# A change to a kernel

A Trainium2 kernel in raw Bass. Each change is traced through the code before it is run; then its result is given, and at the end why.

## The inputs

From the reference program:

~~~python
kernel_name = 'mk_recurrent_d1_jaxref_r8_78caa7'
~~~

The reference program's inputs, by name, type and shape:

~~~text
L0_attn_hidden_states: float32 [2, 1024, 512]
L0_attn_in_proj_w: float32 [10304, 512]
L0_attn_conv_weight: float32 [6144, 4]
L0_attn_conv_bias: float32 [6144]
L0_attn_dt_bias: float32 [64]
L0_attn_A_log: float32 [64]
L0_attn_D: float32 [64]
L0_attn_norm_weight: float32 [4096]
L0_attn_out_proj_w: float32 [512, 4096]
L0_ffn_lora_A: float32 [8, 16, 512]
L0_ffn_lora_B: float32 [8, 512, 16]
L0_ffn_W: float32 [512, 512]
L0_ffn_bias: float32 [512]
L0_ffn_lora_weights: float32 [8]
~~~

## The kernel

This version passes the check below. Parts that the changes do not touch are left out, as marked.

~~~python
from contextlib import ExitStack
import concourse.bass as bass
from concourse import mybir
F32 = mybir.dt.float32
F32R = mybir.dt.float32r
ALU = mybir.AluOpType
ACT = mybir.ActivationFunctionType
P = 128
BATCH, SEQ, DM = 2, 1024, 512
HEADS, HD, NS, GROUPS, TAPS = 64, 64, 128, 8, 4
INNER = HEADS * HD
GC = INNER // GROUPS
GH = HEADS // GROUPS
CONV = INNER + 2 * GROUPS * NS
KT = DM // P
XT = GC // P
MT = XT + 2
BLK = 512
NCH = SEQ // P
CPB = BLK // P
NBLK = SEQ // BLK
# ... lines 22 to 26 left out
NB = GROUPS * NBLK * BATCH
N = NB * CPB
TOK = BATCH * NCH
LAG = 4
DRAIN = 2
STEPS = TOK + LAG
TURN = N // 2 - NCH + 1
class Waits:
    def __init__(self, engine):
        self.engine, self.passed = engine, {}
    def wait_ge(self, sem, n):
        if n > self.passed.get(sem.name, 0):
            self.passed[sem.name] = n
            self.engine.wait_ge(sem, n)
def batch(i):
    return i // (NCH * GROUPS)
def group(i):
    return i // NCH
def inner(i):
# ... lines 46 to 51 stand in the diff
    return (1, 0, 3, 2, 5, 4) if nb == NB // 2 else tuple(range(MT))
def conv_no(nb, m):
    return nb * MT + tile_order(nb).index(m)
# ... lines 55 to 57 left out
def conv_late(i):
    nb, r = i // CPB + 1, i % CPB
    return nb * MT + 2 * r if r < CPB - 1 and nb < NB else None
# ... lines 61 to 63 left out
    nb, at = divmod(k, MT)
    m = tile_order(nb)[at]
    g, blk = nb // NBLK % GROUPS, nb % NBLK
# ... lines 67 to 70 left out
def heads_bc(ap, n=HD):
    return ap.unsqueeze(2).to_broadcast([P, GH, n])
def by_head(ap):
    return ap.rearrange("p (h c) -> p h c", h=GH)
def build(nc, hidden, w_in_t, conv_w, conv_b, dt_bias, a_log, d_skip, norm_w, w_out_t,
          lora_a, lora_b_t, w_ffn_t, ffn_bias, lora_w, out):
    ctx = ExitStack()
    with ctx:
        def sb(name, shape, dt=F32):
            return ctx.enter_context(nc.sbuf_tensor(name, shape, dt))
# ... lines 81 to 85 left out
        rows_d = nc.dram_tensor("rows_d", [BATCH, NCH, HEADS, P], F32).ap()
# ... lines 87 to 92 left out
        wgate_hi = sb("wgate_hi", [P, KT, GC], F32R)
        wgate_lo = sb("wgate_lo", [P, KT, GC], F32R)
# ... lines 95 to 97 left out
        xc = [sb(f"xc{i}", [P, MT, BLK]) for i in range(2)]
        tails = sb("tails", [P, MT, TAPS - 1])
        edge = sb("edge", [P, MT, TAPS - 1])
        edge_in = sb("edge_in", [P, MT, TAPS - 1])
# ... lines 102 to 114 stand in the diff
        prefix_dt = sb("prefix_dt", [P, NCH, P])
        total_bc = sb("total_bc", [P, NCH * HEADS])
# ... lines 117 to 119 left out
        ones = sb("ones", [P, 1])
# ... lines 121 to 130 left out
        mean_square = sb("mean_square", [P, 2])
        rstd_col = sb("rstd_col", [P, 2])
        half = sb("half", [P, 1])
        eps = sb("eps", [P, 1])
        eye = eye8[:, 0, :]
# ... lines 136 to 144 stand in the diff
            nega mm_dt z absz e u negc lnu ru cru dt da dexp zero ecopy estart dstart pfx mm_pt pt
            st_decays10 st_decays11 st_decays00 st_decays01 st_totals10 st_totals11 st_totals00 st_totals01
            st_prefix0 st_prefix1 landed_totals0 landed_totals1
            landed_stage0 landed_stage1 scaled hi_dt lo_dt hi_cx lo_cx hi_cbc lo_cbc hi_gate lo_gate
            hi_out lo_out
# ... lines 150 to 157 stand in the diff
        landed_prefix = [sem(f"landed_prefix{c}") for c in range(NCH)]
        landed_stage = [S["landed_stage0"], S["landed_stage1"]]
        landed_decay = [S["landed_decay0"], S["landed_decay1"], S["landed_decay2"]]
        ffn_st = [S["ffn_st0"], S["ffn_st1"]]
# ... lines 162 to 165 left out
        landed_rows = [S["landed_rows0"], S["landed_rows1"]]
# ... lines 167 to 170 left out
        lora_a_sb, lora_b_sb, lora_bs_sb, bias_sb = (scratch[:, i * DM:(i + 1) * DM] for i in range(4))
# ... lines 172 to 176 left out
        def staged(at, cols):
# ... lines 178 to 186 stand in the diff
            return slice(c * P, (c + 1) * P)
        def block_cols(c):
            return chunk_cols(c % CPB)
# ... lines 190 to 205 left out
        def _(e):
# ... lines 207 to 236 left out
            def rate(q, part):
                if part == 4:
                    rate_store(q)
                if part == 5:
                    rate_totals(q)
# ... lines 242 to 247 left out
            def fetch_conv_bc(g):
# ... lines 249 to 251 left out
                for i in range(2):
                    e.dma_start(staged(1, 2 * NS)[:, :, i * NS:(i + 1) * NS],
                                in_cols(2 * INNER + (i * GROUPS + g % GROUPS) * NS, NS)).then_inc(landed_stage[1], 16)
            def fetch_gate(g):
                if g == 0:
                    w.wait_ge(S["hi_cx"], KT)
                    w.wait_ge(S["lo_cx"], KT)
                else:
                    w.wait_ge(S["hi_out"], XT * g)
# ... lines 261 to 268 stand in the diff
                b, c = batch(i), i % NCH
                w.wait_ge(S["mm_in"], i - 2)
# ... lines 271 to 275 left out
                g = group(i) % GROUPS
# ... lines 277 to 290 stand in the diff
                    w.wait_ge(S["dstart"], 2)
# ... lines 292 to 353 left out
            for i in range(N + DRAIN):
# ... lines 355 to 369 left out
                if i < N:
                    g, at = divmod(i, NCH)
                    left = BATCH * GROUPS - 1 - g
# ... lines 373 to 381 stand in the diff
                    if i - TURN + 1 < NCH:
                        next_fetch(i - TURN + 1)
                    reload_prefix(i)
                if f is not None:
                    if f < NCH:
# ... lines 387 to 393 stand in the diff
                w.wait_ge(st_decays[b, j], 16)
                w.wait_ge(st_totals[b, j], 16)
                w.wait_ge(st_rows[b, j], 16)
            for j in range(NBLK):
                w.wait_ge(st_prefix[j], 16)
                w.wait_ge(ffn_st[j], 16 * NCH)
        @block.scalar
        def _(e):
            w = Waits(e)
# ... lines 403 to 414 stand in the diff
                else:
                    w.wait_ge(landed_stage[1], 48 * g)
                    w.wait_ge(S["mm_conv"], (2 * g - 1) * MT + XT)
# ... lines 418 to 452 left out
            def rate(q, part):
# ... lines 454 to 481 left out
                elif part == 5:
# ... lines 483 to 486 left out
                    e.activation(prefix_dt[:, j * CPB:(j + 1) * CPB, :],
# ... lines 488 to 499 stand in the diff
            for dst, src in [(dtb_sb[0:HEADS, :], dt_bias), (dtb_sb[HEADS:P, :], dt_bias),
                             (nega_sb[0:HEADS, :], a_log), (nega_sb[HEADS:P, :], a_log),
# ... lines 502 to 504 left out
            for s in range(STEPS):
# ... lines 506 to 516 left out
                if s >= LAG:
# ... lines 518 to 524 stand in the diff
                if 3 <= s < 3 + KT:
# ... lines 526 to 528 left out
                if s >= 14:
                    conv(s - 14)
# ... lines 531 to 549 stand in the diff
                    if m == 0:
                        w.wait_ge(S["mm_pt"], 2)
# ... lines 552 to 583 stand in the diff
                        for t in range(XT):
                            tile = g % GROUPS * XT + t
                            e.activation(staged(0, DM)[:, t, :], staged(0, DM)[:, t, :], ACT.Copy,
                                         scale=normw_sb[:, tile:tile + 1]).then_inc(S["scaled"], 1)
                    if at == 2 and left:
                        split_conv_x(g + 1, range(KT))
                    if at == 4 and left:
# ... lines 591 to 602 stand in the diff
            def stats_of(t):
                b, c = token(t)
                src = out_sum[:, c, :] if t < TOK else next_x[:, :]
                if t < TOK:
                    w.wait_ge(landed_x[c], 16 * (t // NCH + 1))
                else:
                    w.wait_ge(S["landed_next"], 16 * (c + 1))
                e.bn_stats(stats[:, c % 2, :], src).then_inc(S["stat"], 1)
                w.wait_ge(S["stat"], t + 1)
                w.wait_ge(S["norm"], t - NCH + 1)
                e.bn_aggr(mean_var[:, c, :], stats[:, c % 2, :]).then_inc(S["mv"], 1)
                w.wait_ge(S["mv"], t + 1)
                e.tensor_scalar(rstd[:, c:c + 1], mean_var[:, c, 1:2], EPS, None, ALU.add).then_inc(S["var"], 1)
            def norm_apply(t):
                b, c = token(t)
                buf = out_sum[:, c, :] if t < TOK else next_x[:, :]
                w.wait_ge(S["rstd"], t + 1)
                e.tensor_scalar(buf, buf, mean_var[:, c, 0:1], rstd[:, c:c + 1], ALU.subtract,
                                ALU.mult).then_inc(S["norm"], 1)
# ... lines 622 to 633 stand in the diff
            def taps(k):
                nb, m, blk, tile = tile_of(k)
                ps, acc = ps_conv[k % 2], xc[nb % 2][:, m, :]
# ... lines 637 to 678 left out
            for s in range(STEPS):
# ... lines 680 to 694 left out
                if s == 3:
# ... lines 696 to 698 left out
                    e.tensor_scalar(nega_sb[:, :], nega_sb[:, :], -1.0, None, ALU.mult).then_inc(S["nega"], 1)
                if 2 <= s <= TOK + 1:
                    norm_lo(s - 2)
                if s >= LAG:
# ... lines 703 to 709 stand in the diff
                        rate(q, part_of(q, n))
                if s > 14:
                    taps(s - 15)
# ... lines 713 to 731 stand in the diff
                        w.wait_ge(landed_totals[c // CPB], 16)
# ... lines 733 to 745 stand in the diff
                    w.wait_ge(S["sdec"], decayed(m - 1) if m > 0 else 0)
# ... lines 747 to 779 stand in the diff
                    w.wait_ge(S["rstd2"], u + 1)
                    if group(u) % GROUPS == 0:
                        if batch(u) > 0:
                            w.wait_ge(S["stored"], 16 * (u % NCH + 1))
                        e.tensor_scalar(acc, ps_out[:, :], scale, None, ALU.mult).then_inc(S["osum"], 1)
# ... lines 785 to 790 stand in the diff
                    e.tensor_tensor(ynt_lo[:, :, :], turns(ps_y), ynt_hi[:, :, :].bitcast(F32),
# ... lines 792 to 807 stand in the diff
        def _(e):
            w = Waits(e)
# ... lines 810 to 819 stand in the diff
                    split_lo(wconv_lo[:, :, 0:GC], staged(0 if g == 0 else 1, GC), wconv_hi[:, :, 0:GC], [t], S["lo_cx"])
# ... lines 821 to 842 left out
            def norm_rstd(t):
                c = token(t)[1]
                w.wait_ge(S["var"], t + 1)
                w.wait_ge(S["half"], 1)
                e.tensor_tensor(rstd[:, c:c + 1], rstd[:, c:c + 1], half[:, :], ALU.pow).then_inc(S["rstd"], 1)
# ... lines 848 to 869 left out
            for s in range(STEPS):
# ... lines 871 to 882 left out
                    split_conv_x(0, [s - 3])
# ... lines 884 to 890 stand in the diff
                if 0 <= m < N:
                    nb, gi = m // CPB, group(m) % GROUPS
# ... lines 893 to 912 stand in the diff
                        if bm == 0:
                            w.wait_ge(S["pt"], 3 + (cm + 1) // CPB)
# ... lines 915 to 932 stand in the diff
                if i < N:
                    g, at = divmod(i, NCH)
                    left = BATCH * GROUPS - 1 - g
                    if at == 0:
                        edges(g)
                    if at == 1:
# ... lines 939 to 948 stand in the diff
                        fin_add(f)
# ... lines 950 to 952 left out
        def _(e):
            w = Waits(e)
            def passes(ps, a, b, n, second, third, done):
                (a_hi, a_lo), (b_hi_, b_lo_) = a, b
                for t in range(n):
                    e.matmul(ps, a_hi(t), b_hi_(t), start=t == 0, stop=False)
                second()
                for t in range(n):
                    e.matmul(ps, a_lo(t), b_hi_(t), start=False, stop=False)
                third()
                for t in range(n - 1):
                    e.matmul(ps, a_hi(t), b_lo_(t), start=False, stop=False)
                e.matmul(ps, a_hi(n - 1), b_lo_(n - 1), start=False, stop=True).then_inc(done, 1)
            def xn_cols(cols):
                return lambda t: xn_hi[:, t, cols], lambda t: xn_lo[:, t, cols]
            def weights(hi, lo, cols):
                return lambda t: hi[:, t, cols], lambda t: lo[:, t, cols]
# ... lines 970 to 982 stand in the diff
            def conv(k):
                nb, m, blk, tile = tile_of(k)
# ... lines 985 to 998 left out
            def rate(q, part):
                b, j = RATES[q]
                if part == 0:
                    ready = (0 if b == 1 else NCH) + (j + 1) * CPB
                    w.wait_ge(S["hi_dt"], KT)
                    w.wait_ge(S["hi"], ready)
                    w.wait_ge(S["z"], q)
                    passes(ps_out[:, :], weights(wout_hi, wout_lo, slice(0, P)),
                           xn_cols(slice(j * BLK, (j + 1) * BLK)), KT,
                           lambda: w.wait_ge(S["lo_dt"], KT), lambda: w.wait_ge(S["lo"], ready), S["mm_dt"])
                elif part == 5:
                    ds = rate_rooms(q)[3]
# ... lines 1011 to 1017 stand in the diff
            for s in range(STEPS):
# ... lines 1019 to 1027 left out
                if 3 <= s < 3 + TOK:
# ... lines 1029 to 1033 left out
                    passes((ps_y if t % 2 == 0 else ps_gate)[:, :], xn_cols(chunk_cols(c)),
                           weights(wgate_hi, wgate_lo, slice(0, GC)), KT,
                           lambda: w.wait_ge(S["lo"], t + 1), lambda: w.wait_ge(S["ffn_lo"], KT), S["mm_ffn"])
# ... lines 1037 to 1039 left out
                if s >= 14:
                    w.wait_ge(S["ffn_wl"], KT)
# ... lines 1042 to 1080 stand in the diff
                    w.wait_ge(S["osum"], u)
                    w.wait_ge(S["hi2"], u + 1)
                    w.wait_ge(S["hi_out"], XT * (gu + 1))
                    passes(ps_out[:, :], (lambda t: ynt_hi[:, t, :], lambda t: ynt_lo[:, t, :]),
                           weights(wout_hi, wout_lo, slice(0, DM)), XT,
# ... lines 1086 to 1136 stand in the diff
    import numpy as np
# ... lines 1138 to 1166 left out
~~~

## The check

Each version is built for the chip and then run in the instruction-level simulator with its race detector on. The run must end, and the outputs must be finite and agree with the reference within bounds. A version can fail by a data race, a semaphore race, a deadlock, NaN or inf, wrong values, a read of memory that it has not written, or a refusal by the build. The simulator fills memory that was never written with NaN and refuses most reads of bytes that still belong to an earlier tile.

## Change 1, to the kernel above

~~~diff
--- before.py
+++ after.py
@@ -46,6 +46,8 @@
     return (NCH - 1) * (i // NCH) + min(i % NCH, NCH - 2) + 1
 def later(i):
     return (NCH - 1) * (i // NCH) + i % NCH
+def gated(i):
+    return range(0, CPB) if i == 0 else range(i + CPB - 1, min(i + CPB, N))
 def decayed(i):
     return (NCH - 2) * (i // NCH) + min(i % NCH, NCH - 3) + 1
 def tile_order(nb):
@@ -102,13 +104,13 @@
         decay = [sb(f"decay{i}", [P, GH * P]) for i in range(3)]
         dtx = [sb(f"dtx{i}", [P, GC]) for i in range(2)]
         skip = sb("skip", [P, GC])
-        xw = [sb(f"xw{i}", [P, GC]) for i in range(2)]
-        b_tok = [sb(f"b_tok{i}", [P, NS]) for i in range(2)]
-        ycs = sb("ycs", [P, GC])
+        xw = sb("xw", [P, GC])
+        b_tok = sb("b_tok", [P, NS])
+        last = sb("last", [P, GH, 1])
         square = sb("square", [P, GC])
         square_sum = sb("square_sum", [P, P])
-        sgate = [sb(f"sgate{i}", [P, XT, 2 * P]) for i in range(2)]
-        prefix_bc = [sb(f"prefix_bc{i}", [P, GC]) for i in range(2)]
+        sgate = sb("sgate", [P, CPB, CPB, P])
+        cpre = [sb(f"cpre{i}", [P, GH, P]) for i in range(2)]
         ynt_hi = sb("ynt_hi", [P, XT, P], F32R)
         ynt_lo = sb("ynt_lo", [P, XT, P], F32R)
         state = [sb(f"state{i}", [NS, GC]) for i in range(2)]
@@ -136,9 +138,9 @@
         def bank(name):
             return ctx.enter_context(nc.psum_tensor(name, [P, 512], F32))
         ps_conv = [bank(f"ps_conv{i}") for i in range(2)]
-        turned_x, ps_cs = bank("turned_x"), bank("ps_cs")
+        turned_x, ps_g = bank("turned_x"), bank("ps_g")
         ps_gate, ps_out, ps_y, ps_s = bank("ps_gate"), bank("ps_out"), bank("ps_y"), bank("ps_s")
-        turned = [turned_x, ps_cs]
+        turned = [turned_x, ps_g]
         S = {name: sem(name) for name in """
             lora_par par eye loraw lora_b stat mv var half rstd norm turn_x hi lo
             wffn landed_ffn landed_dt mm_ffn ffn_wl ffn_wh ffn_lo biased ffn_act ffn_st0 ffn_st1
@@ -150,8 +152,8 @@
             mm_conv tap0 tail edge_in edge_sum taps silu
             landed_decay0 landed_decay1 landed_decay2
             landed_rows0 landed_rows1 st_rows10 st_rows11 st_rows00 st_rows01
-            mm_t dtx scan xw mm_bt b_tok mm_g M skip mm_gate sgate mm_cs mm_in mm_u
-            cs base y state sdec square sum1 sum2 mm_ssq var2 rstd2 yg hi2 lo2 mm_out osum
+            mm_t dtx scan last xw mm_bt b_tok mm_g M skip cpre mm_gate sgate mm_in mm_u
+            y state sdec square sum1 sum2 mm_ssq var2 rstd2 yg hi2 lo2 mm_out osum
             landed_io landed_next fin1 fin2 stored
             """.split()}
         landed_x = [sem(f"landed_x{c}") for c in range(NCH)]
@@ -178,9 +180,13 @@
             return stage[at][:, 0:KT * cols].rearrange("p (t c) -> p t c", t=KT)
         def token(t):
             return (1 - t // NCH, t % NCH) if t < TOK else (1, t - TOK)
-        ffn_out = [g[:, 0:2, :].rearrange("p t i -> p (t i)") for g in sgate]
+        ffn_out = [sgate[:, i, :, :].rearrange("p t i -> p (t i)") for i in range(2)]
         def gate_ready(k):
-            return TOK if k < N // 2 else TOK + min(NCH, 2 * (k // 2 - N // 4) + 2)
+            return TOK if k < N // 2 else TOK + min(NCH, CPB * (k // CPB - N // 2 // CPB + 1))
+        def gate_slot(k):
+            return sgate[:, k % CPB, :, :] if k // CPB % 2 == 0 else sgate[:, :, k % CPB, :]
+        def gate_of(m):
+            return sgate[:, :, m % CPB, :] if m // CPB % 2 == 0 else sgate[:, m % CPB, :, :]
         def turns(ps):
             return ps[:, :].rearrange("p (t c) -> p t c", t=KT)
         def chunk_cols(c):
@@ -261,8 +267,8 @@
                     w.wait_ge(S["lo_out"], XT * g)
                 e.dma_start(staged(0, GC), in_cols(g % GROUPS * GC, GC)).then_inc(landed_stage[0], 16)
             def fetch_out(g):
-                w.wait_ge(S["hi_gate"], KT * (g + 1))
-                w.wait_ge(S["lo_gate"], KT * (g + 1))
+                w.wait_ge(S["hi_gate"], XT * (g + 1))
+                w.wait_ge(S["lo_gate"], XT * (g + 1))
                 e.dma_start(staged(0, DM), w_out_t[g % GROUPS * GC:(g % GROUPS + 1) * GC, :].rearrange(
                     "(t p) c -> p t c", p=P)).then_inc(landed_stage[0], 16)
             def fetch_decays(i):
@@ -277,14 +283,12 @@
                 e.dma_start(decay[i % 3][:, :], decays_d[b, c, g * GH:(g + 1) * GH, :].rearrange(
                     "h i -> (h i)").partition_broadcast(P)).then_inc(landed_decay[i % 3], 16)
             def fetch_rows(i):
-                b, c, k = batch(i), i % NCH, later(i) - 1
-                w.wait_ge(S["cs"], k - 1)
+                b, c, k, g = batch(i), i % NCH, later(i) - 1, group(i) % GROUPS
+                w.wait_ge(S["mm_in"], i - 1)
                 w.wait_ge(st_rows[b, c // CPB], 16)
-                pairs = rows_d[b, c, group(i) % GROUPS * GH:(group(i) % GROUPS + 1) * GH, :].rearrange(
-                    "(t two) i -> two t i", two=2)
-                for half_no in range(2):
-                    e.dma_start(prefix_bc[k % 2][half_no * HD:(half_no + 1) * HD, :].rearrange("p (t i) -> p t i", t=XT),
-                                pairs[half_no].partition_broadcast(HD)).then_inc(landed_rows[k % 2], 16)
+                e.dma_start(cpre[k % 2][:, :, :].rearrange("p h i -> p (h i)"),
+                            rows_d[b, c, g * GH:(g + 1) * GH, :].rearrange("h i -> (h i)").partition_broadcast(P)
+                            ).then_inc(landed_rows[k % 2], 16)
             def next_fetch(c):
                 if c == 0:
                     w.wait_ge(S["mm_pt"], 2)
@@ -373,9 +377,8 @@
                     if at == 0:
                         fetch_out(g)
                     if at == 2 and left:
+                        fetch_gate(g + 1)
                         fetch_conv_bc(g + 1)
-                    if at == 3 and left:
-                        fetch_gate(g + 1)
                     if at == 4 and left > 1:
                         fetch_conv_x(g + 2)
                 if 0 <= i - TURN < NCH:
@@ -387,7 +390,7 @@
                         fetch_x_again(f)
                     else:
                         store(f)
-                if i == 2:
+                if i == 3:
                     rate(3, 5)
             w.wait_ge(S["stored"], 16 * TOK)
             for b, j in RATES:
@@ -403,12 +406,14 @@
             def split_hi(hi, raw, tiles, done):
                 for t in tiles:
                     e.activation(hi[:, t, :], raw[:, t, :], ACT.Copy).then_inc(done, 1)
-            def split_gate(g):
+            def split_gate(g, tiles):
                 w.wait_ge(landed_stage[0], 32 + 32 * g)
-                w.wait_ge(S["mm_gate"], 2 * NCH * g)
                 if g == 0:
                     w.wait_ge(S["mm_ffn"], KT + TOK)
-                split_hi(wgate_hi, staged(0, GC), range(KT), S["hi_gate"])
+                for t in tiles:
+                    w.wait_ge(S["mm_gate"], NCH * g - CPB + t + 1 if g > 0 else 0)
+                    e.activation(wgate_hi[:, :, chunk_cols(t)], staged(0, GC)[:, :, chunk_cols(t)],
+                                 ACT.Copy).then_inc(S["hi_gate"], 1)
             def split_conv_x(g, tiles):
                 if g == 0:
                     w.wait_ge(landed_stage[0], 16)
@@ -488,12 +493,12 @@
                                  ps_s[:, :].rearrange("p (c i) -> p c i", i=P), ACT.Copy).then_inc(S["pt"], 1)
             def norm_hi(t):
                 b, c = token(t)
-                ps = turned[t % 2 if t < TOK else 1]
+                ps = turned[t % 2 if t < TOK else 0]
                 w.wait_ge(S["turn_x"], t + 1)
                 if NCH <= t < TOK:
                     w.wait_ge(S["mm_dt"], 1 + c // CPB)
                 if t >= TOK:
-                    w.wait_ge(S["mm_gate"], 2 * (N // 2 - NCH + 2 * (c // 2) + 2))
+                    w.wait_ge(S["mm_gate"], N // 2 - NCH + (c // CPB + 1) * CPB)
                     w.wait_ge(S["mm_conv"], (NB // 2 - NBLK + 1 + c // CPB) * MT)
                 e.activation(xn_hi[:, :, chunk_cols(c)], turns(ps), ACT.Copy).then_inc(S["hi"], 1)
             e.dma_start(loraw_sb[:, :], lora_w).then_inc(S["lora_par"], 16)
@@ -518,7 +523,7 @@
                     t = s - LAG
                     w.wait_ge(S["biased"], t + 1)
                     w.wait_ge(ffn_st[t % 2], 16 * (t // 2))
-                    e.activation(ffn_out[t % 2], ycs[:, :], ACT.Silu).then_inc(S["ffn_act"], 1)
+                    e.activation(ffn_out[t % 2], skip[:, :], ACT.Silu).then_inc(S["ffn_act"], 1)
                 for q, n in rate_part(s):
                     if q < 3 or n == 0:
                         rate(q, part_of(q, n))
@@ -531,19 +536,31 @@
                     if s > 14:
                         silu(s - 15)
             silu(MT - 1)
-            split_gate(0)
+            split_gate(0, range(XT))
             for i in range(N + DRAIN):
-                m = i - 1
+                m, u = i - 1, i - DRAIN
                 g, at = divmod(i, NCH)
                 left = BATCH * GROUPS - 1 - g
                 if 0 <= m < N and conv_late(m) is not None:
                     conv(conv_late(m))
+                if u >= 0:
+                    w.wait_ge(S["mm_ssq"], u + 1)
+                    w.wait_ge(S["M"], min(i, N))
+                    w.wait_ge(S["rstd2"], u - 1)
+                    w.wait_ge(S["half"], 2)
+                    e.activation(mean_square[:, u % 2:u % 2 + 1], ps_g[:, 2 * P:2 * P + 1], ACT.Identity, bias=eps[:, :],
+                                 scale=1.0 / GC).then_inc(S["var2"], 1)
+                if 0 <= m < N and conv_late(m) is not None:
                     silu(conv_late(m))
                 if i < N and at == 1:
                     w.wait_ge(S["scaled"], XT * (g + 1))
                     w.wait_ge(S["mm_dt"], len(RATES))
                     w.wait_ge(S["mm_out"], NCH * g)
                     split_hi(wout_hi, staged(0, DM), range(XT), S["hi_out"])
+                if i < N and at < NCH - 1:
+                    w.wait_ge(S["mm_bt"], inner(i))
+                    w.wait_ge(S["mm_u"], inner(i) - 1)
+                    e.activation(b_tok[:, :], ps_g[:, 0:P], ACT.Copy).then_inc(S["b_tok"], 1)
                 if 0 <= m < N:
                     w.wait_ge(S["y"], m + 1)
                     w.wait_ge(S["sum2"], m)
@@ -552,32 +569,28 @@
                         w.wait_ge(S["dstart"], 2)
                         w.wait_ge(st_rows[1, 1], 16)
                     e.activation(square[:, :], ps_y[:, :], ACT.Square).then_inc(S["square"], 1)
+                if 0 <= i - TURN < NCH:
+                    norm_hi(TOK + i - TURN)
                 if i < N and conv_early(i) is not None:
                     conv(conv_early(i))
                 if 0 <= m < N:
                     w.wait_ge(S["yg"], m + 1)
                     w.wait_ge(S["mm_out"], m)
                     e.activation(ynt_hi[:, :, :], turns(ps_y), ACT.Copy).then_inc(S["hi2"], 1)
-                for k in ([0, 1] if i == 0 else [i + 1] if i + 1 < N else []):
-                    w.wait_ge(S["mm_gate"], 2 * k + 2)
-                    w.wait_ge(S["yg"], k // 2 * 2 - 2)
-                    w.wait_ge(ffn_st[k % 2], 16 * NCH)
-                    e.activation(sgate[k // 2 % 2][:, k % 2 * 2:k % 2 * 2 + 2, :],
-                                 ps_gate[:, :].rearrange("p (t i) -> p t i", t=2), ACT.Silu).then_inc(S["sgate"], 1)
-                if i < N and at < NCH - 1:
-                    w.wait_ge(S["mm_bt"], inner(i))
-                    w.wait_ge(S["mm_ssq"], i)
-                    w.wait_ge(S["mm_u"], inner(i) - 2)
-                    e.activation(b_tok[(inner(i) - 1) % 2][:, :], ps_s[:, 0:P], ACT.Copy).then_inc(S["b_tok"], 1)
-                if 0 <= m < N:
-                    w.wait_ge(S["mm_ssq"], m + 1)
-                    w.wait_ge(S["rstd2"], m - 1)
-                    w.wait_ge(S["half"], 2)
-                    e.activation(mean_square[:, m % 2:m % 2 + 1], ps_s[:, 2 * P:2 * P + 1], ACT.Identity, bias=eps[:, :],
-                                 scale=1.0 / GC).then_inc(S["var2"], 1)
+                if i == 3:
+                    rate(3, 5)
+                for k in gated(i):
+                    w.wait_ge(S["mm_gate"], k + 1)
+                    w.wait_ge(S["yg"], k - CPB + 1 if k >= CPB else 0)
+                    if k < CPB:
+                        w.wait_ge(ffn_st[0], 16 * NCH)
+                        w.wait_ge(ffn_st[1], 16 * NCH)
+                    e.activation(gate_slot(k), turns(ps_gate), ACT.Silu).then_inc(S["sgate"], 1)
                 if i < N:
-                    if at == 6 and left:
-                        split_gate(g + 1)
+                    if at == 3 and left:
+                        split_gate(g + 1, (0, 1))
+                    if at == 5 and left:
+                        split_gate(g + 1, (2, 3))
                     if at == 0:
                         w.wait_ge(landed_stage[0], 48 + 32 * g)
                         w.wait_ge(S["par"], 128)
@@ -591,12 +604,10 @@
                         split_conv_bc(g + 1, range(KT))
                     if conv_early(i) is not None:
                         silu(conv_early(i))
-                if 0 <= i - TURN < NCH:
-                    norm_hi(TOK + i - TURN)
-                if i in (0, 1, 2):
+                if i in (0, 1):
                     if i == 0:
                         rate(3, 1)
-                    rate(3, (2, 3, 5)[i])
+                    rate(3, (2, 3)[i])
         @block.vector
         def _(e):
             w = Waits(e)
@@ -622,12 +633,12 @@
             def norm_lo(t):
                 b, c = token(t)
                 cols = chunk_cols(c)
-                ps = turned[t % 2 if t < TOK else 1]
+                ps = turned[t % 2 if t < TOK else 0]
                 w.wait_ge(S["hi"], t + 1)
                 if NCH <= t < TOK:
                     w.wait_ge(S["mm_dt"], 1 + c // CPB)
                 if t >= TOK:
-                    w.wait_ge(S["mm_gate"], 2 * (N // 2 - NCH + 2 * (c // 2) + 2))
+                    w.wait_ge(S["mm_gate"], N // 2 - NCH + (c // CPB + 1) * CPB)
                     w.wait_ge(S["mm_conv"], (NB // 2 - NBLK + 1 + c // CPB) * MT)
                 e.tensor_tensor(xn_lo[:, :, cols], turns(ps), xn_hi[:, :, cols].bitcast(F32),
                                 ALU.subtract).then_inc(S["lo"], 1)
@@ -703,7 +714,7 @@
                     t = s - LAG
                     w.wait_ge(S["mm_ffn"], KT + t + 1)
                     w.wait_ge(S["ffn_act"], t)
-                    e.tensor_tensor(ycs[:, :], (ps_y if t % 2 == 0 else ps_gate)[:, :], bias_sb,
+                    e.tensor_tensor(skip[:, :], (ps_y if t % 2 == 0 else ps_gate)[:, :], bias_sb,
                                     ALU.add).then_inc(S["biased"], 1)
                 for q, n in rate_part(s):
                     if q < 3:
@@ -713,19 +724,13 @@
             taps(MT - 1)
             for i in range(N + DRAIN):
                 m, u = i - 1, i - DRAIN
-                bm, cm = batch(m), m % NCH
-                if 0 <= m < N and cm > 0:
-                    k = later(m) - 1
-                    w.wait_ge(S["mm_cs"], k + 1)
-                    w.wait_ge(landed_rows[k % 2], 32 * (k // 2 + 1))
-                    w.wait_ge(S["base"], k)
-                    w.wait_ge(S["ffn_act"], TOK)
-                    e.tensor_tensor(ycs[:, :], ps_cs[:, :], prefix_bc[k % 2][:, :], ALU.mult).then_inc(S["cs"], 1)
+                cm = m % NCH
                 if 0 <= m < N and conv_late(m) is not None:
                     taps(conv_late(m))
                 if i < N:
                     b, c, g = batch(i), i % NCH, group(i) % GROUPS
                     dx, d = dtx[i % 2], decay[i % 3]
+                    step_size = prefix_dt[:, c, HEADS + g * GH:HEADS + (g + 1) * GH]
                     w.wait_ge(S["mm_t"], i + 1)
                     if b == 0:
                         w.wait_ge(S["pt"], 3 + c // CPB)
@@ -733,13 +738,29 @@
                     else:
                         w.wait_ge(landed_prefix[c], 32)
                     w.wait_ge(S["mm_in"], i - 1)
-                    e.tensor_tensor(by_head(dx[:, :]), by_head(turned_x[:, :]),
-                                    heads_bc(prefix_dt[:, c, HEADS + g * GH:HEADS + (g + 1) * GH]),
+                    e.tensor_tensor(by_head(dx[:, :]), by_head(turned_x[:, :]), heads_bc(step_size),
                                     ALU.mult).then_inc(S["dtx"], 1)
+                    if 0 <= i - TURN < NCH:
+                        stats_of(TOK + i - TURN)
                     w.wait_ge(landed_decay[i % 3], 16 * (i // 3 + 1))
                     w.wait_ge(S["eye"], 2)
                     e.tensor_tensor_scan(d[:, :], d[:, :], eye8[:, :, :].rearrange("p h i -> p (h i)"), 0.0,
                                          ALU.mult, ALU.add).then_inc(S["scan"], 1)
+                    if 0 <= i - TURN < NCH:
+                        norm_apply(TOK + i - TURN)
+                    if c < NCH - 1:
+                        w.wait_ge(S["scan"], i + 1)
+                        w.wait_ge(S["xw"], inner(i) - 1)
+                        e.tensor_tensor(last[:, :, :], by_head(d[:, :])[:, :, P - 1:P], step_size.unsqueeze(2),
+                                        ALU.mult).then_inc(S["last"], 1)
+                        w.wait_ge(S["last"], inner(i))
+                        w.wait_ge(S["mm_u"], inner(i) - 1)
+                        e.tensor_tensor(by_head(xw[:, :]), by_head(turned_x[:, :]),
+                                        last[:, :, :].to_broadcast([P, GH, HD]), ALU.mult).then_inc(S["xw"], 1)
+                if 0 <= m < N:
+                    w.wait_ge(S["mm_in"], m + 1)
+                    w.wait_ge(S["skip"], m + 1)
+                    e.tensor_tensor(ps_y[:, :], ps_y[:, :], skip[:, :], ALU.add).then_inc(S["y"], 1)
                 if 0 <= m < N and cm < NCH - 1:
                     new = state[(group(m) + cm) % 2]
                     w.wait_ge(S["mm_u"], inner(m))
@@ -747,33 +768,16 @@
                     if cm > 0:
                         e.tensor_tensor(new[:, :], ps_s[:, :], new[:, :], ALU.add).then_inc(S["state"], 1)
                     else:
-                        w.wait_ge(S["mm_cs"], later(m - 2) if m > 0 else 0)
+                        w.wait_ge(S["mm_in"], m - 1)
                         e.tensor_copy(new[:, :], ps_s[:, :]).then_inc(S["state"], 1)
-                if 0 <= m < N:
-                    w.wait_ge(S["mm_in"], m + 1)
-                    w.wait_ge(S["skip"], m + 1)
-                    if cm > 0:
-                        w.wait_ge(S["base"], later(m))
-                    e.tensor_tensor(ps_y[:, :], ps_y[:, :], skip[:, :], ALU.add).then_inc(S["y"], 1)
-                if i < N:
-                    if c < NCH - 1:
-                        w.wait_ge(S["dtx"], i + 1)
-                        w.wait_ge(S["scan"], i + 1)
-                        w.wait_ge(S["mm_u"], inner(i) - 2)
-                        e.tensor_tensor(by_head(xw[(inner(i) - 1) % 2][:, :]), by_head(dx[:, :]),
-                                        by_head(d[:, :])[:, :, P - 1:P].to_broadcast([P, GH, HD]),
-                                        ALU.mult).then_inc(S["xw"], 1)
-                    if 0 <= i - TURN < NCH:
-                        stats_of(TOK + i - TURN)
-                    if i == 0:
-                        rate(3, 1)
-                    if i == 2:
-                        rate(3, 4)
+                if i == 0:
+                    rate(3, 1)
+                if i == 2:
+                    rate(3, 4)
                 if 0 <= m < N:
                     w.wait_ge(S["square"], m + 1)
-                    w.wait_ge(S["sgate"], m // 2 * 2 + 2)
-                    e.tensor_tensor(turns(ps_y), turns(ps_y), sgate[m // 2 % 2][:, :, m % 2 * P:(m % 2 + 1) * P],
-                                    ALU.mult).then_inc(S["yg"], 1)
+                    w.wait_ge(S["sgate"], m // CPB * CPB + CPB)
+                    e.tensor_tensor(turns(ps_y), turns(ps_y), gate_of(m), ALU.mult).then_inc(S["yg"], 1)
                 if u >= 0:
                     acc, scale = out_sum[:, u % NCH, :], rstd_col[:, u % 2:u % 2 + 1]
                     w.wait_ge(S["mm_out"], u + 1)
@@ -785,6 +789,8 @@
                     else:
                         w.wait_ge(S["osum"], u - NCH + 1)
                         e.scalar_tensor_tensor(acc, ps_out[:, :], scale, acc, ALU.mult, ALU.add).then_inc(S["osum"], 1)
+                if 0 <= i - TURN < NCH:
+                    norm_lo(TOK + i - TURN)
                 if 0 <= m < N:
                     w.wait_ge(S["hi2"], m + 1)
                     w.wait_ge(S["mm_out"], m)
@@ -792,16 +798,13 @@
                                     ALU.subtract).then_inc(S["lo2"], 1)
                 if i < N and conv_early(i) is not None:
                     taps(conv_early(i))
-                if 0 <= i - TURN < NCH:
-                    norm_apply(TOK + i - TURN)
-                if 0 <= i - TURN < NCH:
-                    norm_lo(TOK + i - TURN)
                 if i < N:
                     w.wait_ge(S["scan"], i + 1)
                     w.wait_ge(S["mm_g"], i + 1)
-                    w.wait_ge(S["xw"], inner(i))
+                    w.wait_ge(S["last"], inner(i))
                     e.tensor_tensor(by_head(d[:, :]), by_head(d[:, :]),
-                                    ps_s[:, 0:P].unsqueeze(1).to_broadcast([P, GH, P]), ALU.mult).then_inc(S["M"], 1)
+                                    ps_g[:, P:2 * P].unsqueeze(1).to_broadcast([P, GH, P]),
+                                    ALU.mult).then_inc(S["M"], 1)
                 if i in (0, 1):
                     rate(3, (2, 3)[i])
         @block.gpsimd
@@ -810,10 +813,12 @@
             def split_lo(lo, raw, hi, tiles, done):
                 for t in tiles:
                     e.tensor_tensor(lo[:, t, :], raw[:, t, :], hi[:, t, :].bitcast(F32), ALU.subtract).then_inc(done, 1)
-            def split_gate(g):
-                for t in range(KT):
-                    w.wait_ge(S["hi_gate"], KT * g + t + 1)
-                    split_lo(wgate_lo, staged(0, GC), wgate_hi, [t], S["lo_gate"])
+            def split_gate(g, tiles):
+                for t in tiles:
+                    cols = chunk_cols(t)
+                    w.wait_ge(S["hi_gate"], XT * g + t + 1)
+                    e.tensor_tensor(wgate_lo[:, :, cols], staged(0, GC)[:, :, cols], wgate_hi[:, :, cols].bitcast(F32),
+                                    ALU.subtract).then_inc(S["lo_gate"], 1)
             def split_conv_x(g, tiles):
                 for t in tiles:
                     w.wait_ge(S["hi_cx"], KT * g + t + 1)
@@ -884,7 +889,7 @@
                 if 8 <= s < 8 + KT:
                     split_conv_bc(0, [s - 8])
             adding = None
-            split_gate(0)
+            split_gate(0, range(XT))
             for i in range(N + DRAIN):
                 m, u = i - 1, i - DRAIN
                 f = finished(i)
@@ -893,20 +898,31 @@
                     w.wait_ge(S["silu"], max(conv_no(nb, t) for t in range(XT)) + 1)
                     w.wait_ge(S["par"], 128)
                     w.wait_ge(S["y"], m)
+                    w.wait_ge(S["ffn_act"], TOK)
                     e.tensor_tensor(turns(skip), xc[nb % 2][:, 0:XT, block_cols(m % NCH)],
                                     dskip_sb[:, gi * XT:(gi + 1) * XT].unsqueeze(2).to_broadcast([P, XT, P]),
                                     ALU.mult).then_inc(S["skip"], 1)
-                    if m % NCH > 0:
-                        w.wait_ge(S["skip"], m + 1)
-                        w.wait_ge(S["cs"], later(m))
-                        e.tensor_tensor(skip[:, :], skip[:, :], ycs[:, :], ALU.add).then_inc(S["base"], 1)
                 if u >= 0:
                     col = slice(u % 2, u % 2 + 1)
                     w.wait_ge(S["var2"], u + 1)
                     w.wait_ge(S["osum"], u - 1)
                     e.tensor_tensor(rstd_col[:, col], mean_square[:, col], half[:, :], ALU.pow).then_inc(S["rstd2"], 1)
+                if 0 <= i - TURN < NCH:
+                    norm_rstd(TOK + i - TURN)
+                if i < N and i % NCH > 0:
+                    k = later(i) - 1
+                    w.wait_ge(landed_rows[k % 2], 16 * (k // 2 + 1))
+                    w.wait_ge(S["silu"], conv_no(i // CPB, XT + 1) + 1)
+                    e.tensor_tensor(cpre[k % 2][:, :, :], cpre[k % 2][:, :, :],
+                                    xc[i // CPB % 2][:, XT + 1, block_cols(i % NCH)].unsqueeze(1).to_broadcast(
+                                        [P, GH, P]), ALU.mult).then_inc(S["cpre"], 1)
                 if 0 <= m < N:
                     bm, cm, gm = batch(m), m % NCH, group(m) % GROUPS
+                    w.wait_ge(S["square"], m + 1)
+                    e.tensor_tensor(square[:, 0:2 * P], square[:, 0:2 * P], square[:, 2 * P:], ALU.add).then_inc(S["sum1"], 1)
+                    w.wait_ge(S["sum1"], m + 1)
+                    w.wait_ge(S["mm_ssq"], m)
+                    e.tensor_tensor(square_sum[:, :], square[:, 0:P], square[:, P:2 * P], ALU.add).then_inc(S["sum2"], 1)
                     if cm < NCH - 2:
                         new, dec = state[(group(m) + cm) % 2], state[(group(m) + cm + 1) % 2]
                         w.wait_ge(S["state"], inner(m))
@@ -915,18 +931,11 @@
                             w.wait_ge(landed_totals[(cm + 1) // CPB], 16)
                         else:
                             w.wait_ge(landed_prefix[cm + 1], 32)
-                        w.wait_ge(S["mm_cs"], later(m) if cm > 0 else later(m - 1) if m > 0 else 0)
+                        w.wait_ge(S["mm_in"], m + 1 if cm > 0 else m)
                         w.wait_ge(S["sdec"], decayed(m - 1) if m > 0 else 0)
                         first = (cm + 1) * HEADS + gm * GH
                         e.tensor_tensor(by_head(dec[:, :]), by_head(new[:, :]), heads_bc(total_bc[:, first:first + GH]),
                                         ALU.mult).then_inc(S["sdec"], 1)
-                    w.wait_ge(S["square"], m + 1)
-                    e.tensor_tensor(square[:, 0:2 * P], square[:, 0:2 * P], square[:, 2 * P:], ALU.add).then_inc(S["sum1"], 1)
-                    w.wait_ge(S["sum1"], m + 1)
-                    w.wait_ge(S["mm_ssq"], m)
-                    e.tensor_tensor(square_sum[:, :], square[:, 0:P], square[:, P:2 * P], ALU.add).then_inc(S["sum2"], 1)
-                if 0 <= i - TURN < NCH:
-                    norm_rstd(TOK + i - TURN)
                 if adding is not None:
                     fin_add(adding)
                     adding = None
@@ -939,10 +948,12 @@
                         split_out(g, range(XT))
                     if at == 2 and left:
                         split_conv_x(g + 1, range(KT))
+                    if at == 3 and left:
+                        split_gate(g + 1, (0, 1))
                     if at == 4 and left:
                         split_conv_bc(g + 1, range(KT))
-                    if at == 6 and left:
-                        split_gate(g + 1)
+                    if at == 5 and left:
+                        split_gate(g + 1, (2, 3))
                 if f is not None:
                     fin_multiply(f)
                     if f >= NCH:
@@ -970,13 +981,14 @@
             def turn_x(t):
                 b, c = token(t)
                 src = out_sum[:, c, :] if t < TOK else next_x[:, :]
-                ps = turned[t % 2 if t < TOK else 1]
+                ps = turned[t % 2 if t < TOK else 0]
                 w.wait_ge(S["norm"], t + 1)
                 w.wait_ge(S["eye"], 2)
                 if t < TOK:
                     w.wait_ge(S["lo"], t - 1)
                 else:
-                    w.wait_ge(S["cs"], later(TURN + c - 1))
+                    w.wait_ge(S["dtx"], TURN + c + 1)
+                    w.wait_ge(S["xw"], inner(TURN + c))
                 for k in range(KT - 1):
                     e.transpose(ps[:, k * P:(k + 1) * P], src[:, k * P:(k + 1) * P], eye)
                 e.transpose(ps[:, (KT - 1) * P:], src[:, (KT - 1) * P:], eye).then_inc(S["turn_x"], 1)
@@ -1011,7 +1023,7 @@
                     w.wait_ge(S["pfx"], q + 1)
                     w.wait_ge(S["pt"], q)
                     if q == 3:
-                        w.wait_ge(S["M"], 3)
+                        w.wait_ge(S["state"], 3)
                     for i in range(CPB - 1):
                         e.transpose(ps_s[:, i * P:(i + 1) * P], ds[:, i * P:(i + 1) * P], eye)
                     e.transpose(ps_s[:, (CPB - 1) * P:], ds[:, (CPB - 1) * P:], eye).then_inc(S["mm_pt"], 1)
@@ -1042,39 +1054,28 @@
                     conv(s - 14)
             def turn_xc(i):
                 nb = i // CPB
-                w.wait_ge(S["lo"], TOK - 1)
+                w.wait_ge(S["lo"], TOK - 1 + max(0, min(i - TURN, NCH)))
                 w.wait_ge(S["dtx"], i)
+                w.wait_ge(S["xw"], inner(i - 1) if i > 0 else 0)
                 for t in range(XT):
                     w.wait_ge(S["silu"], conv_no(nb, t) + 1)
                     tr = e.transpose(turned_x[:, t * P:(t + 1) * P], xc[nb % 2][:, t, block_cols(i % NCH)], eye)
                 tr.then_inc(S["mm_t"], 1)
             def gate(k):
-                cols = slice(k // 2 % (NCH // 2) * 2 * P, (k // 2 % (NCH // 2) + 1) * 2 * P)
-                ready, group_no = gate_ready(k), k // NCH
+                t, blk, group_no = k % XT, k // XT % NBLK, k // NCH
                 w.wait_ge(S["biased"], TOK)
                 w.wait_ge(S["sgate"], k)
-                w.wait_ge(S["hi_gate"], KT * (group_no + 1))
-                w.wait_ge(S["hi"], ready)
-                for t in range(2):
-                    passes(ps_gate[:, t * 2 * P:(t + 1) * 2 * P],
-                           weights(wgate_hi, wgate_lo, chunk_cols(k % 2 * 2 + t)), xn_cols(cols), KT,
-                           lambda: w.wait_ge(S["lo_gate"], KT * (group_no + 1)), lambda: w.wait_ge(S["lo"], ready),
-                           S["mm_gate"])
+                w.wait_ge(S["hi_gate"], XT * group_no + t + 1)
+                w.wait_ge(S["hi"], gate_ready(k))
+                passes(ps_gate[:, :], weights(wgate_hi, wgate_lo, chunk_cols(t)),
+                       xn_cols(slice(blk * BLK, (blk + 1) * BLK)), KT,
+                       lambda: w.wait_ge(S["lo_gate"], XT * group_no + t + 1),
+                       lambda: w.wait_ge(S["lo"], gate_ready(k)), S["mm_gate"])
             turn_xc(0)
             for i in range(N + DRAIN):
                 m, u = i - 1, i - DRAIN
                 xb, cc = xc[i // CPB % 2], block_cols(i % NCH)
                 cm, gm = m % NCH, group(m)
-                if 0 <= m < N and cm > 0:
-                    w.wait_ge(S["lo"], TOK + max(0, min(i - TURN, NCH)))
-                    w.wait_ge(S["cs"], later(m) - 1)
-                    w.wait_ge(S["state"], inner(m - 1))
-                    before = state[(gm + cm - 1) % 2]
-                    for t in range(XT):
-                        c_state = e.matmul(ps_cs[:, t * P:(t + 1) * P], before[:, t * P:(t + 1) * P],
-                                           xc[m // CPB % 2][:, XT + 1, block_cols(cm)], start=True, stop=True,
-                                           skip_group_check=True)
-                    c_state.then_inc(S["mm_cs"], 1)
                 if u >= 0:
                     gu = group(u)
                     w.wait_ge(S["z"], len(RATES))
@@ -1086,51 +1087,63 @@
                            lambda: w.wait_ge(S["lo2"], u + 1), lambda: w.wait_ge(S["lo_out"], XT * (gu + 1)),
                            S["mm_out"])
                 if 0 <= m < N:
+                    mx, dx = decay[m % 3], dtx[m % 2]
                     w.wait_ge(S["M"], m + 1)
-                    w.wait_ge(S["pt"], 3 if i < 3 else 4)
-                    if cm < NCH - 1:
-                        at = (inner(m) - 1) % 2
-                        w.wait_ge(S["b_tok"], inner(m))
-                        w.wait_ge(S["xw"], inner(m))
-                        e.matmul(ps_s[:, :], b_tok[at][:, :], xw[at][:, :], start=True, stop=True).then_inc(S["mm_u"], 1)
-                    mx, dx = decay[m % 3], dtx[m % 2]
                     w.wait_ge(S["biased"], TOK)
                     w.wait_ge(S["dtx"], m + 1)
                     w.wait_ge(S["lo2"], m)
-                    for h in range(GH):
-                        rows, cols = slice(h % 2 * HD, (h % 2 + 1) * HD), slice(h // 2 * P, (h // 2 + 1) * P)
-                        mixed = e.matmul(ps_y[rows, cols], dx[:, h * HD:(h + 1) * HD], mx[:, h * P:(h + 1) * P],
-                                         start=True, stop=True, skip_group_check=True)
+                    if cm > 0:
+                        w.wait_ge(S["state"], inner(m - 1))
+                        w.wait_ge(S["cpre"], later(m))
+                        before, c_left = state[(gm + cm - 1) % 2], cpre[(later(m) - 1) % 2]
+                    for two in range(0, GH, 2):
+                        for h in (two, two + 1):
+                            y_h = ps_y[h % 2 * HD:(h % 2 + 1) * HD, h // 2 * P:(h // 2 + 1) * P]
+                            mixed = e.matmul(y_h, dx[:, h * HD:(h + 1) * HD], mx[:, h * P:(h + 1) * P], start=True,
+                                             stop=cm == 0, skip_group_check=True)
+                        if cm > 0:
+                            for h in (two, two + 1):
+                                y_h = ps_y[h % 2 * HD:(h % 2 + 1) * HD, h // 2 * P:(h // 2 + 1) * P]
+                                mixed = e.matmul(y_h, before[:, h * HD:(h + 1) * HD], c_left[:, h, :], start=False,
+                                                 stop=True, skip_group_check=True)
                     mixed.then_inc(S["mm_in"], 1)
+                if i < N and i % NCH < NCH - 1:
+                    w.wait_ge(S["silu"], conv_no(i // CPB, XT) + 1)
+                    w.wait_ge(S["var2"], u + 1 if u >= 0 else 0)
+                    w.wait_ge(S["lo"], TOK)
+                    e.transpose(ps_g[:, 0:P], xb[:, XT, cc], eye).then_inc(S["mm_bt"], 1)
                 if i < N and conv_early(i) is not None:
                     conv(conv_early(i))
-                for k in ([0, 1] if i == 0 else [i + 1] if i + 1 < N else []):
-                    gate(k)
-                if i < N and i % NCH < NCH - 1:
-                    w.wait_ge(S["silu"], conv_no(i // CPB, XT) + 1)
-                    w.wait_ge(S["state"], inner(m) if m >= 0 else 0)
-                    w.wait_ge(S["pt"], 3)
-                    e.transpose(ps_s[:, 0:P], xb[:, XT, cc], eye).then_inc(S["mm_bt"], 1)
-                if 0 <= m < N:
-                    w.wait_ge(S["eye"], 3)
-                    w.wait_ge(S["state"], inner(m))
-                    w.wait_ge(S["sum2"], m + 1)
-                    e.matmul(ps_s[:, 2 * P:2 * P + 1], square_sum[:, :], ones[:, :], start=True, stop=True,
-                             skip_group_check=True).then_inc(S["mm_ssq"], 1)
                 if 0 <= i - TURN < NCH:
                     turn_x(TOK + i - TURN)
+                for k in gated(i):
+                    gate(k)
+                if i == 3:
+                    rate(3, 5)
+                if i < N and i % NCH < NCH - 1:
+                    w.wait_ge(S["pt"], 3 if i < 3 else 4)
+                    w.wait_ge(S["b_tok"], inner(i))
+                    w.wait_ge(S["xw"], inner(i))
+                    w.wait_ge(S["state"], inner(m) if m >= 0 else 0)
+                    e.matmul(ps_s[:, :], b_tok[:, :], xw[:, :], start=True, stop=True).then_inc(S["mm_u"], 1)
                 if i < N and conv_late(i) is not None:
                     conv(conv_late(i))
                 if i + 1 < N:
                     turn_xc(i + 1)
+                if 0 <= m < N:
+                    w.wait_ge(S["eye"], 3)
+                    w.wait_ge(S["sum2"], m + 1)
+                    w.wait_ge(S["var2"], u + 1 if u >= 0 else 0)
+                    if i < N and i % NCH < NCH - 1:
+                        w.wait_ge(S["b_tok"], inner(i))
+                    e.matmul(ps_g[:, 2 * P:2 * P + 1], square_sum[:, :], ones[:, :], start=True, stop=True,
+                             skip_group_check=True).then_inc(S["mm_ssq"], 1)
                 if i < N:
                     w.wait_ge(S["silu"], conv_no(i // CPB, XT + 1) + 1)
-                    w.wait_ge(S["var2"], i)
                     if i % NCH < NCH - 1:
                         w.wait_ge(S["b_tok"], inner(i))
-                    e.matmul(ps_s[:, 0:P], xb[:, XT, cc], xb[:, XT + 1, cc], start=True, stop=True).then_inc(S["mm_g"], 1)
-                if i == 2:
-                    rate(3, 5)
+                    e.matmul(ps_g[:, P:2 * P], xb[:, XT, cc], xb[:, XT + 1, cc], start=True, stop=True,
+                             skip_group_check=True).then_inc(S["mm_g"], 1)
 def kernel(L0_attn_hidden_states, L0_attn_in_proj_w, L0_attn_conv_weight, L0_attn_conv_bias, L0_attn_dt_bias,
            L0_attn_A_log, L0_attn_D, L0_attn_norm_weight, L0_attn_out_proj_w, L0_ffn_lora_A, L0_ffn_lora_B,
            L0_ffn_W, L0_ffn_bias, L0_ffn_lora_weights):
~~~

### Trace

1. Diff in order.
- `gated(i)` added: gates 0..3 at i=0, then k=i+3.
- SBUF: `xw` and `b_tok` single, `last` new, `ycs` gone, `sgate` [4,4,128], `cpre` replaces `prefix_bc`. `ps_cs` becomes `ps_g`. Semaphores `cs`, `base`, `mm_cs` go; `last`, `cpre` come.
- `gate_ready` and `ffn_out` are rewritten; `gate_slot` and `gate_of` are new.
- Sync: `fetch_out` counts, `fetch_rows` into `cpre`, `fetch_gate` at 2, `rate(3, 5)` at i=3.
- ScalarE: tiled `split_gate`; `norm_hi` reads `turned[0]` and moves up; `var2` and `b_tok` read `ps_g`; FFN silu reads `skip`.
- VectorE: `norm_lo` on `turned[0]`; `last` from `d` and `step_size`, `xw` from `turned_x` and `last`; `M` from `ps_g`; `norm_apply` earlier.
- GpSimd: split by tile, `cpre` multiply, no base add, decay waits on `mm_in`.
- TensorE: `turn_x` into `turned_x`, new waits in `turn_xc`, whole-block gates, state term accumulated in `ps_y`, `mm_u` at i, ssq and G in `ps_g`.
Constants: N=128, TOK=16, NCH=8, CPB=4, TURN=57.

2. Gate layout. `gate(k)` yields 128 channels by 512 tokens. Even blocks store `[t, chunk]`, read as `sgate[:, :, m % CPB, :]`; odd blocks store `[chunk, t]`, read as `sgate[:, m % CPB, :, :]`. Overwriting for k=4 replaces chunk 0 of block 0, needing yg 1; the wait is `k - CPB + 1` = 1. For m=4 (i=5) sgate 8 is needed, and k=7 is issued at i=4. Consistent.

3. Gate weights. At i=3, `NCH * g - CPB + t + 1` with g=1 gives 5 and 6 for t=0,1; gates 4 and 5 last read those tiles in group 0. PE has issued k=6 by then. k=8 at i=5 waits hi_gate 5, supplied at i=3; k=10 at i=7 waits 7, supplied at i=5. No cycle.

4. `ps_y` accumulation. Does the next pair's start destroy the previous pair's sum? The Trainium skill's PSUM page says the first-matmul flag clears written bits over the bank and quadrants written, not data. Within a pair, heads write rows 0-63 and 64-127, then both `start=False` matmuls follow on the same columns before the next `start=True`. Each adds where its bit is set, and finished columns keep their data.

5. `ps_g` sharing. TensorE's transpose at i follows `M` ≥ i and `var2` ≥ u+1. ScalarE's var2 read waits `w.wait_ge(S["M"], min(i, N))`, so it does not overlap VectorE's M read. ssq and G wait on `b_tok` inner(i). At i%8=7 no transpose runs, and ssq's own `var2` wait holds. At i=0 `lo` ≥ 16 frees the bank from setup. Each pair of engines is ordered.

6. `xw`, `b_tok`, `last`, `ps_s`. `b_tok` and `xw` are rewritten after `mm_u` ≥ inner(i)-1. `last` is rewritten after `xw` ≥ inner(i)-1, and read after `last` ≥ inner(i). `M` overwrites `d` only after `last`. `mm_u` waits `state` inner(m), the reader of its bank. At i=3, `rate(3, 5)` waits `state` 3, reached by m=2; the following `mm_u` waits `pt` 4. Clean.

7. State and `cpre`. `fetch_rows` at `mm_in` ≥ i-1 frees the slot used by i-2 or earlier. The decay writes the buffer just read after `mm_in` ≥ m+1 (m at cm=0, where the old reader is m-1). The copy at cm=0 replaces cm=5's state, whose reader is m-2, count m-1. All match.

8. Refilling xn. `norm_hi` for c=0 at i=57 waits mm_gate 60; gate 59 was issued at i=56. For c=4 at i=61 it waits 64; gate 63 was at i=60. Gate 64 at i=61 waits hi 20, reached by c=3 at i=60. Good.

9. Sharing `turned_x`. It now holds both the x transposes of `turn_xc` and those of `turn_x(TOK + c)`. First direction, i=57: `turn_x(16)` waits `dtx` 58 and `xw` inner(57), so both VectorE reads of token 57 are over before the overwrite. That holds.

10. Second direction: may `turn_xc(58)`, issued later in trip 57, overwrite the bank before the norm reads end? The readers are ScalarE `norm_hi(16)` ("`turns(ps)`", inc `hi` to 17) and VectorE `norm_lo(16)` (inc `lo` to 17). The guard is `w.wait_ge(S["lo"], TOK - 1 + max(0, min(i - TURN, NCH)))` with argument 58: 15+1 = 16. That value was reached by `norm_lo(15)` in setup, and TensorE already waited on `lo` 16 in setup, so nothing is emitted. The needed count is 17. The base TOK-1 suited setup, where only even t used `turned_x` (t=14 gives 15).

11. Does another wait close it? After `turn_x(16)` in trip 57 TensorE passes:
- gate(60): `sgate` ≥ 60, ScalarE trip 56; hi/lo 16.
- `mm_u`: `b_tok` inner(57), issued by ScalarE before `norm_hi`; `xw`; `state` inner(56), all before VectorE's `norm_lo`.
- `conv(92)`: its lines are left out. It belongs to nb=15, whose xn is the old batch's block 1, and its bank's previous tile is 90, treated by `taps(conv_late(56))` at the head of VectorE's trip 57. Nothing printed ties it to lo 17.
- `turn_xc(58)` itself: `dtx` 58, `xw` inner(57), silu of nb=14, all old.
None implies `norm_hi(16)` or `norm_lo(16)`. VectorE reaches `norm_lo` only after `yg`, and the `mm_out` wait, so TensorE can run ahead.

12. Later trips repeat it: `turn_xc(59)` asks for 17 while `norm_lo(17)` gives 18. `turn_xc(65)` asks for 15+8=23 against 24. The deficit is one each time. No deadlock comes from a wait that is too small.

13. Weighing. TensorE writes to the `turned_x` bank while ScalarE and VectorE read it with nothing ordering them, starting at trip 57. Wrong xn values for the second batch would be a consequence, but the detector would meet the unordered access first. Everything earlier traced closed on its waits. The forecast is a data race on `turned_x`.

Verdict before the run: it fails with a data race (chance of passing: 4 in 100).

### Result

The version failed with a data race.

~~~text
PsumBankConflict: PSUM bank conflict (core 0): PE WRITE(turned_x) and the earlier Activation READ(turned_x) both use PSUM bank 2, partitions 0-31, and nothing orders them: the earlier instruction is Activation instruction #874 and engine PE is only synchronized with Activation instructions through #872.
Prior Instruction I-2638 : ACT Activation wait:S[s_turn_x]>=17 out=[dt.float32r@xn_hi_set:[[4096, 128], [1024, 4], [1, 128]]] in=[dt.float32@turned_x_set:[[512, 128], [1, 512]], 0, 1, 0] func=ActivationFunctionType.Copy  update:S[s_hi]++1
Current Instruction I-17242 :  PE Matmult out=[dt.float32@turned_x_set:[[512, 128], [1, 128]]] in=[dt.float32@eye8_set:[[1024, 128], [1, 128]], dt.float32@xc0_set+256:[[3072, 128], [1, 128]]] start_tensor_calc=True stop_tensor_calc=True is_transpose=True tile_size=(128, 128) tile_position=(0, 0) 
~~~

## Trying a fix

Step 10 found this fault. Activation #874, waiting `turn_x` 17, is `norm_hi(16)`; the PE write from `xc0+256`, chunk 2 of an even block, is `turn_xc(58)`. Its `lo` wait asks 16 where 17 is needed, so PE knows Activation only through #872.

~~~diff
--- before.py
+++ after.py
@@ -1055,5 +1055,5 @@
             def turn_xc(i):
                 nb = i // CPB
-                w.wait_ge(S["lo"], TOK - 1 + max(0, min(i - TURN, NCH)))
+                w.wait_ge(S["lo"], TOK + max(0, min(i - TURN, NCH)))
                 w.wait_ge(S["dtx"], i)
                 w.wait_ge(S["xw"], inner(i - 1) if i > 0 else 0)
~~~

`turn_xc(58)` now waits for `lo` 17 and `turn_xc(65)` for 24, so each follows `norm_lo`, which itself waited for `norm_hi`. Before `norm_lo(16)` VectorE needs only `mm_in` 57, `mm_out` 56 and `turn_x` 17 from TensorE, all issued ahead of the new wait, so no cycle appears in printed code. At setup 16 is reached by `norm_lo(15)`. The left-out lines and a second fault in this large rewrite remain the risk. Chance of passing: 83 in 100.

The patched version passed the check.

The run bears out the cause: with one more `lo` count the check passes (not run on a chip). The patch cures the fault and takes nothing from the change. `turn_xc(0)` now also asks for `norm_lo(15)`, which it does not need; TensorE has already waited for `lo` 16 in setup, so nothing more is emitted there. The forecast's "needs only" is false: VectorE also waits `mm_t` 58, `mm_u` 50, `mm_gate` 60 and `mm_conv` 90, all issued earlier too.

## Why change 1 failed

The rule is the Trainium skill's page "PSUM — Partial Sum Buffer": two engines on one bank and quadrant must be ordered, since the hardware does not arbitrate. The missing order comes from the code. A chip could be harmed by a collision, or by norm data overwritten before it is read.

In the kernel before the change these norms used `ps_cs`, and the wait before the `mm_cs` matmuls counted from `TOK`.

The trace in hindsight. The forecast before the first run was right. Steps 10 and 11 decided it, and both hold. The result confirms the Activation side of the race. It also settles the doubt in step 11 over the left-out lines of `conv`: they did not order TensorE after `norm_hi(16)`. The VectorE race with `norm_lo(16)` follows from the same count but is not in the message. The patched version passed, so no second fault that the check can see lay behind the first.

To carry over. When a PSUM tenant moves to another bank, recount every wait that guards that bank's next overwrite against the last reader's increment. A base that was right for the old alternation, here `TOK - 1`, can be one short and already satisfied.
